# A change to a kernel

A Trainium2 kernel in Tile for eight cores. Each change is traced through the code before it is run; then its result is given, and at the end why.

## The inputs

From the reference program:

~~~python
kernel_name = 'mk_flamingo_gated_d1_seqx_r4_ab5aec'
~~~

The reference program's inputs, by name, type and shape, before any split over the cores:

~~~text
x: bfloat16 [4, 512, 512]
ctx_2048: bfloat16 [4, 1024, 512]
g_xattn: bfloat16 [1]
g_ffn: bfloat16 [1]
L0_xattn_wq: bfloat16 [512, 512]
L0_xattn_bq: bfloat16 [512]
L0_xattn_wkv: bfloat16 [1024, 512]
L0_xattn_bkv: bfloat16 [1024]
L0_xattn_wp: bfloat16 [512, 512]
L0_xattn_bp: bfloat16 [512]
L0_ffn_gate_w: bfloat16 [512, 1536]
L0_ffn_up_w: bfloat16 [512, 1536]
L0_ffn_down_w: bfloat16 [1536, 512]
L0_ffn_gate_scale: bfloat16 [1536]
L0_ffn_up_scale: bfloat16 [1536]
L0_ffn_down_scale: bfloat16 [512]
~~~

## The kernel

This version passes the check below. Lines that stand in the diff are not repeated here, as marked.

~~~python
from contextlib import ExitStack
import concourse.bass as bass
from concourse import mybir
from concourse.libnrt import PhysicalAddress, get_dma_mask_from_physical
from concourse.masks import make_identity
from concourse.replica_groups import logical_to_physical_core_id
FP = mybir.dt.float32
BF = mybir.dt.bfloat16
U16 = mybir.dt.uint16
I32 = mybir.dt.int32
ACT = mybir.ActivationFunctionType
ALU = mybir.AluOpType
AX = mybir.AxisListType
PSUM = bass.MemoryType.PSUM
SUM_LO, SUM_HI = 1e-20, 1e25
MAGIC = 12582912.0
SCALE = 1.0 / (32.0 ** 0.5)
ALL8 = ("core_a", "core_b", "hbm")
BATCH = ("core_a", "core_b")
def input_shard_spec():
    return {
        "x": (BATCH, "hbm", None),
        "ctx_2048": (BATCH, "hbm", None),
        "L0_xattn_wq": ("hbm", None),
        "L0_xattn_bq": ("hbm",),
        "L0_xattn_wp": (ALL8, None),
        "L0_ffn_gate_w": (BATCH, "hbm"),
        "L0_ffn_up_w": (BATCH, "hbm"),
        "L0_ffn_down_w": (None, ALL8),
        "L0_ffn_gate_scale": ("hbm",),
        "L0_ffn_up_scale": ("hbm",),
        "L0_ffn_down_scale": (ALL8,),
    }
def _phys(arm, r):
    return logical_to_physical_core_id(arm.logical - arm.logical % 8 + r, arm.node_id_4)
def _target(arm, r):
    ph = _phys(arm, r)
    pa = PhysicalAddress.from_phys(ph, node_id=arm.node_id_4)
    return dict(
        pid=pa.pnc,
        routing_id=pa.rid,
        dma_engine_mask=get_dma_mask_from_physical(arm.pa.phys, ph),
    )
def _count(arm, src, dst):
    return bin(get_dma_mask_from_physical(_phys(arm, src), _phys(arm, dst))).count("1")
def kernel(tc, ins, outs):
    nc = tc.nc
    out = outs[0]
    V, S, G, T = nc.vector, nc.scalar, nc.gpsimd, nc.tensor
    POOL = mybir.EngineType.Pool
    with ExitStack() as st:
        sb = st.enter_context(tc.tile_pool(name="sb", bufs=1))
        wk = st.enter_context(tc.tile_pool(name="wk", bufs=2))
        pp = st.enter_context(tc.tile_pool(name="pp", bufs=4))
        ps = st.enter_context(tc.tile_pool(name="ps", bufs=1, space=PSUM))
        def s_tile():
            return ps.tile([128, 2, 512], FP, tag="s", bufs=2, name="s")
        def b_tile(dt=FP):
            return ps.tile([128, 512] if dt == FP else [128, 1024], dt, tag="b", bufs=3, name="b")
        ctx_sb = sb.tile([128, 4, 512], BF, name="ctx_sb")
        cv = ins["ctx_2048"].rearrange("a (t p) c -> p (a t) c", p=128)
# ... lines 62 to 103 stand in the diff
        ident = sb.tile([128, 128], BF, name="ident")
# ... lines 105 to 127 stand in the diff
        land2 = [sb.tile([128, 8, 512], BF, name=f"land2{t}") for t in range(2)]
        bad1 = sb.tile([1, 16], FP, name="bad1")
# ... lines 130 to 140 stand in the diff
                cc.remote_dma(dst[:], src[:], remote_sem=sem, **_target(arm, me ^ 1))
                cc.wait_inc(sem, _count(arm, me ^ 1, me), acquire=[dst[:]])
        def transpose4(dst, src_blocks, copier):
            n = src_blocks[0].shape[0]
            p = b_tile(BF)
            for k in range(4):
                T.transpose(p[:, k * n:(k + 1) * n], src_blocks[k], ident[:n, :n])
            copier(dst, p[:, 0:4 * n].rearrange("p (k n) -> p k n", k=4))
        def vcopy(o, i):
            V.tensor_copy(o, i)
        def acopy(o, i):
            S.activation(o, i, ACT.Copy)
        def ctx_tile(t):
            transpose4(ctxS[:, :, t * 128:(t + 1) * 128], [ctx_sb[:, t, k * 128:(k + 1) * 128] for k in range(4)], acopy)
        def ln_stats(src, tag):
            stt = wk.tile([128, 6], FP, name=f"st{tag}", tag="bnst")
            V.bn_stats(stt[:], src)
            mv = sb.tile([128, 2], FP, name=f"mv{tag}")
            V.bn_aggr(mv[:], stt[:])
            ve = sb.tile([128, 1], FP, name=f"ve{tag}")
            V.tensor_scalar(ve[:], mv[:, 1:2], 1e-5, None, op0=ALU.add)
# ... lines 162 to 184 stand in the diff
            iv = sb.tile([128, 1], FP, name=f"iv{t}")
            V.reciprocal(iv[:], sx[:])
# ... lines 187 to 210 stand in the diff
        G.memset(vS[:, :, :, 32:33], 1.0)
        def ctx_rhs(half, k):
            return (ctxS, ctxR)[half][:, k, :]
        def k_proj(j, half, act):
            p = b_tile()
            for k in range(4):
                T.matmul(p[:], wkvT[:, k, j * 128:(j + 1) * 128], ctx_rhs(half, k), start=(k == 0), stop=(k == 3))
            o = kT[j][:, half * 512:(half + 1) * 512]
            if act:
                S.activation(o, p[:], ACT.Identity, bias=bkf[:, j:j + 1])
            else:
                V.tensor_scalar(o, p[:], bkf[:, j:j + 1], None, op0=ALU.add)
        def q_proj(j, slot):
            src = (xT[0], xR[0], xR[1], xT[1])[slot]
            p = b_tile()
# ... lines 226 to 256 stand in the diff
            V.tensor_scalar(sw[:], am[:], 1.0 / 127.0, 1e-8, op0=ALU.mult, op1=ALU.max)
            iv = sb.tile([64, 1], FP, name="wpiv")
# ... lines 259 to 272 stand in the diff
            sl, hp, half = tiles[n]
            j, r0 = hp // 2, (hp % 2) * 64
            s = s_tile()
            for kk in range(4):
                for hh in range(2):
                    r = r0 + 32 * hh
                    T.matmul(s[:, hh, kk * 128:(kk + 1) * 128],
                             kT[j][r:r + 32, half * 512 + kk * 128: half * 512 + (kk + 1) * 128],
                             qT[j][r:r + 32, sl, :], start=True, stop=True, tile_position=(r, 0))
            s_of[n] = s
        def ex(n):
# ... lines 284 to 294 stand in the diff
                    T.matmul(op[:, hd, :], p[:, hh, kk * 128:(kk + 1) * 128], vS[:, half * 4 + kk, hd, :],
                             start=(n % 8 == 0 and hh == 0 and kk == 0), stop=(half == 1 and kk == 3), skip_group_check=True)
        sums = sb.tile([128, 4, 8], FP, name="sums")
        def check_sums():
            ok = sb.tile([128, 32], FP, name="ok")
            fl = sums[:].rearrange("p s h -> p (s h)")
            V.tensor_scalar(ok[:], fl, SUM_LO, None, op0=ALU.is_ge)
            V.scalar_tensor_tensor(ok[:], fl, SUM_HI, ok[:], op0=ALU.is_le, op1=ALU.mult)
            okm = sb.tile([128, 1], FP, name="okm")
# ... lines 304 to 313 stand in the diff
            tot = sb.tile([1, 1], FP, name="tot")
            V.tensor_reduce(tot[:], bad8[:], axis=AX.XY, op=ALU.add)
# ... lines 316 to 332 stand in the diff
                    G.tensor_copy(wpr[:, 2 * i + e, :].rearrange("p (r o) -> p r o", r=8), src[:, :, bass.ds(off, 64)])
        def block(t, own, other, dst, tail, v=""):
            am2 = sb.tile([128, 2], FP, name=f"oam2{v or t}")
            V.tensor_reduce(am2[:, 1:2], other[:], axis=AX.X, op=ALU.max, apply_absolute_value=True)
            V.tensor_reduce(am2[:, 0:1], own[:], axis=AX.X, op=ALU.max, apply_absolute_value=True)
            so = sb.tile([128, 1], FP, name=f"so{v or t}")
            V.tensor_tensor(so[:], am2[:, 0:1], am2[:, 1:2], op=ALU.max)
            V.tensor_scalar(so[:], so[:], 1.0 / 127.0, 1e-8, op0=ALU.mult, op1=ALU.max)
            iv = sb.tile([128, 1], FP, name=f"oiv{v or t}")
            V.reciprocal(iv[:], so[:])
            oq = wk.tile([128, 512], BF, name="oq", tag="xd")
# ... lines 344 to 370 stand in the diff
                tt = wk.tile([128, 512], FP, name="tt", tag="qb")
                V.scalar_tensor_tensor(tt[:], th[:], 1.0, gp, op0=ALU.add, op1=ALU.mult)
                V.tensor_tensor(fu[:, g * 4:(g + 1) * 4, :].rearrange("p c n -> p (c n)"), up, tt[:], op=ALU.mult)
            for g in range(3):
                if tail:
                    s = s_tile()
                    pw = (s[:, 0, :], s[:, 1, :])
                else:
                    pw = (b_tile()[:], b_tile()[:])
                for w, base in ((0, 0), (1, 768)):
                    for c4 in range(4):
# ... lines 382 to 496 stand in the diff
                for half in range(2):
                    T.matmul(s[:, half, :], qT[j][r:r + 32, sl, :], kT[j][r:r + 32, half * 512:(half + 1) * 512],
                             start=True, stop=True, tile_position=(r, 0))
                mx = wk.tile([128, 1], FP, name="mx", tag="mx")
                V.tensor_reduce(mx[:], s[:], axis=AX.XY, op=ALU.max)
                V.tensor_scalar(mx[:], mx[:], -SCALE, None, op0=ALU.mult)
                p = pp.tile([128, 2, 512], BF, name="p", tag="p")
                S.activation(p[:], s[:], ACT.Exp, bias=mx[:], scale=SCALE)
                tp = b_tile(BF)
                for kc in range(8):
                    T.transpose(tp[:, kc * 128:(kc + 1) * 128], p[:, kc // 4, (kc % 4) * 128:(kc % 4 + 1) * 128], ident[:])
                pT = pp.tile([128, 8, 128], BF, name="pT", tag="p")
                V.tensor_copy(pT[:].rearrange("p k q -> p (k q)"), tp[:])
                for kc in range(8):
                    T.matmul(op[:, hd, :], pT[:, kc, :], vS[:, kc, hd, :], start=(kc == 0 and hd == 0), stop=(kc == 7),
# ... lines 512 to 519 stand in the diff
            pair_send(oR2[0], oS2[0], s_p0)
            exact(2, oS2[1][:])
            pair_send(oR2[1], oS2[1], s_p1)
            exact(0, own0[:])
            exact(3, own1[:])
# ... lines 525 to 529 stand in the diff
~~~

## The check

Each version is built for the chip and then run in the instruction-level simulator with its race detector on. The run must end, and the outputs must be finite and agree with the reference within bounds. A version can fail by a data race, a semaphore race, a deadlock, NaN or inf, wrong values, a read of memory that it has not written, or a refusal by the build. The simulator fills memory that was never written with NaN and refuses most reads of bytes that still belong to an earlier tile. Tile gives a tile its slot at its first write; tiles of one tag take their slots in the order in which the code first writes them, while other ready work may be reordered; a deadlock over slots is found when the kernel is built. The race detector takes semaphore waits and drains, with what follows from them, as order. Queue order serves between TensorE's matmuls and transposes, except in the row-tile case below; on another engine it does not order a compute instruction's write after an earlier compute instruction's read, whatever the distance. It also counts as data races, when nothing orders them, two engines on one PSUM bank and 32-partition quadrant, reads included; two matmuls from different row tiles of one tiling mode into one bank and quadrant; and two Pool instructions in which different Q7 cores both read or both write the same 16 partitions, the cores being counted from each operand's start partition. A wait on an engine's compute instruction covers its earlier compute instructions. Most reads of SBUF or PSUM bytes last written under another tensor's name are refused, padding included.

## Change 1, to the kernel above

~~~diff
--- before.py
+++ after.py
@@ -62,42 +62,46 @@
         x_sb = sb.tile([128, 2, 512], BF, name="x_sb")
         xv = ins["x"].rearrange("a (t p) c -> p (a t) c", p=128)
         wq_sb = sb.tile([128, 2, 512], BF, name="wq_sb")
-        wkv_sb = sb.tile([128, 4, 512], BF, name="wkv_sb")
+        wkv_sb = sb.tile([128, 4, 512], BF, name="wkv_sb", tag="wkv_sb")
         S.dma_start(out=ctx_sb[:, 0:2], in_=cv[:, 0:2])
         nc.sync.dma_start(out=x_sb[:, 0], in_=xv[:, 0])
-        nc.sync.dma_start(out=wq_sb[:], in_=ins["L0_xattn_wq"].rearrange("(t p) c -> p t c", p=128))
+        wqv = ins["L0_xattn_wq"].rearrange("(t p) c -> p t c", p=128)
+        nc.sync.dma_start(out=wq_sb[:, 0], in_=wqv[:, 0])
         S.dma_start(out=ctx_sb[:, 2:4], in_=cv[:, 2:4])
         spid = nc.sync.partition_id()
         h256 = (spid % 2) * 256
         wkv = ins["L0_xattn_wkv"]
-        nc.sync.dma_start(out=wkv_sb[:, 0:2], in_=wkv[bass.ds(h256, 256), :].rearrange("(t p) c -> p t c", p=128))
-        nc.sync.dma_start(out=x_sb[:, 1], in_=xv[:, 1])
-        nc.sync.dma_start(out=wkv_sb[:, 2:4], in_=wkv[bass.ds(h256 + 512, 256), :].rearrange("(t p) c -> p t c", p=128))
+        bkv = ins["L0_xattn_bkv"]
         bk_sb = sb.tile([128, 2], BF, name="bk_sb")
-        bkv = ins["L0_xattn_bkv"]
         bq_sb = sb.tile([128, 2], BF, name="bq_sb")
         bv_b = sb.tile([128, 256], BF, name="bv_b")
         bp_b = sb.tile([128, 512], BF, name="bp_b")
         g_b = sb.tile([128, 2], BF, name="g_b")
+        wp_sb = sb.tile([64, 512], BF, name="wp_sb")
+        gud = sb.tile([128, 2304], BF, name="gud")
+        sc_b = sb.tile([128, 1600], BF, name="sc_b")
+        nc.sync.dma_start(out=wkv_sb[:, 0:2], in_=wkv[bass.ds(h256, 256), :].rearrange("(t p) c -> p t c", p=128))
+        nc.sync.dma_start(out=bk_sb[:], in_=bkv[bass.ds(h256, 256)].rearrange("(t p) -> p t", p=128))
         nc.sync.dma_start(out=bq_sb[:], in_=ins["L0_xattn_bq"].rearrange("(t p) -> p t", p=128))
-        nc.sync.dma_start(out=bk_sb[:], in_=bkv[bass.ds(h256, 256)].rearrange("(t p) -> p t", p=128))
-        nc.sync.dma_start(out=bv_b[:], in_=bkv[bass.ds(h256 + 512, 256)].partition_broadcast(128))
-        wp_sb = sb.tile([64, 512], BF, name="wp_sb")
-        nc.sync.dma_start(out=wp_sb[:], in_=ins["L0_xattn_wp"][:, :])
-        gud = sb.tile([128, 2304], BF, name="gud")
+        nc.sync.dma_start(out=wq_sb[:, 1], in_=wqv[:, 1])
+        nc.sync.dma_start(out=wkv_sb[:, 2:4], in_=wkv[bass.ds(h256 + 512, 256), :].rearrange("(t p) c -> p t c", p=128))
+        nc.sync.dma_start(out=x_sb[:, 1], in_=xv[:, 1])
         nc.sync.dma_start(out=gud[:, 0:768], in_=ins["L0_ffn_gate_w"][:, :])
         nc.sync.dma_start(out=gud[:, 768:1536], in_=ins["L0_ffn_up_w"][:, :])
+        nc.sync.dma_start(out=sc_b[:, 0:768], in_=ins["L0_ffn_gate_scale"][:].partition_broadcast(128))
+        nc.sync.dma_start(out=sc_b[:, 768:1536], in_=ins["L0_ffn_up_scale"][:].partition_broadcast(128))
+        nc.sync.dma_start(out=wp_sb[:], in_=ins["L0_xattn_wp"][:, :])
         nc.sync.dma_start(out=gud[:, 1536:2304].rearrange("p (c o) -> p c o", c=12),
                           in_=ins["L0_ffn_down_w"].rearrange("(c p) o -> p c o", p=128))
-        sc_b = sb.tile([128, 1600], BF, name="sc_b")
-        nc.sync.dma_start(out=sc_b[:, 0:768], in_=ins["L0_ffn_gate_scale"][:].partition_broadcast(128))
-        nc.sync.dma_start(out=sc_b[:, 768:1536], in_=ins["L0_ffn_up_scale"][:].partition_broadcast(128))
         nc.sync.dma_start(out=sc_b[:, 1536:1600], in_=ins["L0_ffn_down_scale"][:].partition_broadcast(128))
+        nc.sync.dma_start(out=g_b[:, 1:2], in_=ins["g_ffn"][:].partition_broadcast(128))
+        nc.sync.dma_start(out=g_b[:, 0:1], in_=ins["g_xattn"][:].partition_broadcast(128))
+        nc.sync.dma_start(out=bv_b[:], in_=bkv[bass.ds(h256 + 512, 256)].partition_broadcast(128))
         nc.sync.dma_start(out=bp_b[:], in_=ins["L0_xattn_bp"][:].partition_broadcast(128))
-        nc.sync.dma_start(out=g_b[:, 0:1], in_=ins["g_xattn"][:].partition_broadcast(128))
-        nc.sync.dma_start(out=g_b[:, 1:2], in_=ins["g_ffn"][:].partition_broadcast(128))
-        ms = tc.manual_schedule(engines={mybir.EngineType.PE, mybir.EngineType.Activation})
+        ms = tc.manual_schedule(engines={mybir.EngineType.PE, mybir.EngineType.Activation, mybir.EngineType.DVE})
         ms.__enter__()
+        junk = sb.tile([128, 512], BF, name="junk")
+        V.memset(junk[:], 1.0)
         warm = sb.tile([128, 1], FP, name="warm")
         V.memset(warm[:], 0.0)
         S.activation(warm[:], warm[:], ACT.Tanh)
@@ -105,23 +109,28 @@
         make_identity(nc, ident[:])
         ones = sb.tile([128, 1], BF, name="ones")
         V.memset(ones[:], 1.0)
+        magic = sb.tile([128, 1], FP, name="magic")
+        V.memset(magic[:], MAGIC)
         mhalf = sb.tile([128, 1], FP, name="mhalf")
         V.memset(mhalf[:], -0.5)
         tg = sb.tile([128, 2], FP, name="tg")
         bkf = sb.tile([128, 2], FP, name="bkf")
         bqf = sb.tile([128, 2], FP, name="bqf")
-        G.tensor_copy(bkf[:], bk_sb[:])
-        G.tensor_copy(bqf[:], bq_sb[:])
         ctxS = sb.tile([128, 4, 512], BF, name="ctxS")
         ctxR = sb.tile([128, 4, 512], BF, name="ctxR")
         xT = [sb.tile([128, 4, 128], BF, name=f"xT{t}") for t in range(2)]
         xR = [sb.tile([128, 4, 128], BF, name=f"xR{t}") for t in range(2)]
-        pay = sb.tile([128, 2560], BF, name="pay")
-        allw = sb.tile([128, 8, 2560], BF, name="allw")
+        payp = sb.tile([128, 4, 64], BF, name="payp")
+        payg = sb.tile([128, 1536], BF, name="payg")
+        payd = sb.tile([128, 12, 64], BF, name="payd")
+        allp = sb.tile([128, 8, 256], BF, name="allp")
+        allg = sb.tile([128, 8, 1536], BF, name="allg")
+        alld = sb.tile([128, 8, 768], BF, name="alld")
         oS = [sb.tile([128, 256], BF, name=f"oS{t}") for t in range(2)]
         oR = [sb.tile([128, 256], BF, name=f"oR{t}") for t in range(2)]
         fin = [sb.tile([128, 512], BF, name=f"fin{t}") for t in range(2)]
-        land = [sb.tile([128, 8, 512], BF, name=f"land{t}") for t in range(2)]
+        land0 = sb.tile([128, 8, 512], BF, name="land0")
+        land1 = [sb.tile([128, 8, 256], BF, name=f"land1{t}") for t in range(2)]
         oS2 = [sb.tile([128, 256], BF, name=f"oS2{t}") for t in range(2)]
         oR2 = [sb.tile([128, 256], BF, name=f"oR2{t}") for t in range(2)]
         fin2 = [sb.tile([128, 512], BF, name=f"fin2{t}") for t in range(2)]
@@ -130,11 +139,12 @@
         bad8 = sb.tile([1, 8, 16], FP, name="bad8")
         cc = st.enter_context(tc.collective(
             replica_groups=[list(range(8))],
-            shared_outs=[ctxR[:], xR[0][:], xR[1][:], allw[:], oR[0][:], oR[1][:], land[0][:], land[1][:],
+            shared_outs=[ctxR[:], xR[0][:], xR[1][:], allp[:], allg[:], alld[:], oR[0][:], oR[1][:],
+                         land0[:], land1[0][:], land1[1][:],
                          bad8[:], oR2[0][:], oR2[1][:], land2[0][:], land2[1][:]],
-            sems=13,
+            sems=16,
         ))
-        s_c, s_x0, s_x1, s_w, s_o0, s_o1, s_f0, s_f1, s_bad, s_p0, s_p1, s_g0, s_g1 = cc.sems
+        s_c, s_x0, s_x1, s_wp, s_wg, s_wd, s_o0, s_o1, s_f0, s_f1, s_f2, s_bad, s_p0, s_p1, s_g0, s_g1 = cc.sems
         def pair_send(dst, src, sem):
             for arm in tc.SwitchCoreId([POOL]):
                 me = arm.logical % 8
@@ -162,23 +172,30 @@
             rstd = sb.tile([128, 1], FP, name=f"rstd{tag}")
             G.tensor_tensor(rstd[:], ve[:], mhalf[:], op=ALU.pow)
             return mv[:, 0:1], rstd
-        def quant(dst, src, scl, sx):
+        def quant(dst, src, scl, sx, first=None, rest=None):
+            rest = rest or V
+            n, w = src.shape[0], src.shape[1]
             a = wk.tile([128, 512], FP, name="qa", tag="qa")
-            n = src.shape[0]
-            w = src.shape[1]
-            V.tensor_scalar(a[:n, :w], src, scl, 127.0, op0=ALU.mult, op1=ALU.min)
+            if first is S:
+                S.activation(a[:n, :w], src, ACT.Identity, bias=magic[:n], scale=scl)
+            else:
+                V.tensor_scalar(a[:n, :w], src, scl, MAGIC, op0=ALU.mult, op1=ALU.add)
             b = wk.tile([128, 512], FP, name="qb", tag="qb")
-            V.tensor_scalar(b[:n, :w], a[:n, :w], -127.0, MAGIC, op0=ALU.max, op1=ALU.add)
+            rest.tensor_scalar(b[:n, :w], a[:n, :w], MAGIC + 127.0, MAGIC - 127.0, op0=ALU.min, op1=ALU.max)
             if sx is None:
-                V.tensor_scalar(dst, b[:n, :w], MAGIC, None, op0=ALU.subtract)
+                rest.tensor_scalar(dst, b[:n, :w], MAGIC, None, op0=ALU.subtract)
             else:
-                V.tensor_scalar(dst, b[:n, :w], MAGIC, sx, op0=ALU.subtract, op1=ALU.mult)
-        def x_tile(t):
+                rest.tensor_scalar(dst, b[:n, :w], MAGIC, sx, op0=ALU.subtract, op1=ALU.mult)
+        xst = {}
+        def x_stats(t):
             mean, rstd = ln_stats(x_sb[:, t], f"x{t}")
             xc = wk.tile([128, 512], FP, name="xc", tag="xc")
             V.tensor_scalar(xc[:], x_sb[:, t], mean, None, op0=ALU.subtract)
             am = sb.tile([128, 1], FP, name=f"am{t}")
             V.tensor_reduce(am[:], xc[:], axis=AX.X, op=ALU.max, apply_absolute_value=True)
+            xst[t] = rstd, xc, am
+        def x_quant(t):
+            rstd, xc, am = xst[t]
             sx = sb.tile([128, 1], FP, name=f"sx{t}")
             V.tensor_scalar(sx[:], am[:], rstd[:], 1.0 / 127.0, op0=ALU.mult, op1=ALU.mult)
             V.tensor_scalar(sx[:], sx[:], 1e-8, None, op0=ALU.max)
@@ -187,24 +204,30 @@
             V.tensor_scalar(iv[:], iv[:], rstd[:], None, op0=ALU.mult)
             xd = wk.tile([128, 512], BF, name="xd", tag="xd")
             quant(xd[:], xc[:], iv[:], sx[:])
-            transpose4(xT[t][:], [xd[:, k * 128:(k + 1) * 128] for k in range(4)], vcopy)
+            xst[t] = xd
+        def x_out(t):
+            transpose4(xT[t][:], [xst[t][:, k * 128:(k + 1) * 128] for k in range(4)], vcopy)
             pair_send(xR[t], xT[t], (s_x0, s_x1)[t])
         wqT = sb.tile([128, 4, 256], BF, name="wqT")
-        wqs = []
-        def wq_tile(j):
+        wqs, wqi, wqd = [], [], []
+        def wq_stats(j):
             am = sb.tile([128, 1], FP, name=f"wam{j}")
             V.tensor_reduce(am[:], wq_sb[:, j], axis=AX.X, op=ALU.max, apply_absolute_value=True)
             sw = sb.tile([128, 1], FP, name=f"wqs{j}")
             V.tensor_scalar(sw[:], am[:], 1.0 / 127.0, 1e-8, op0=ALU.mult, op1=ALU.max)
             iv = sb.tile([128, 1], FP, name=f"wiv{j}")
             V.reciprocal(iv[:], sw[:])
-            wd = wk.tile([128, 512], BF, name="wd", tag="xd")
-            quant(wd[:], wq_sb[:, j], iv[:], None)
-            transpose4(wqT[:, :, j * 128:(j + 1) * 128], [wd[:, k * 128:(k + 1) * 128] for k in range(4)], vcopy)
             wqs.append(sw)
+            wqi.append(iv)
+        def wq_quant(j, rest):
+            wd = sb.tile([128, 512], BF, name=f"wd{j}")
+            quant(wd[:], wq_sb[:, j], wqi[j][:], None, S, rest)
+            wqd.append(wd)
+        def wq_out(j):
+            transpose4(wqT[:, :, j * 128:(j + 1) * 128], [wqd[j][:, k * 128:(k + 1) * 128] for k in range(4)], vcopy)
         wkvT = sb.tile([128, 4, 512], BF, name="wkvT")
-        def wkv_tile(t):
-            transpose4(wkvT[:, :, t * 128:(t + 1) * 128], [wkv_sb[:, t, k * 128:(k + 1) * 128] for k in range(4)], acopy)
+        def wkv_tile(t, copier):
+            transpose4(wkvT[:, :, t * 128:(t + 1) * 128], [wkv_sb[:, t, k * 128:(k + 1) * 128] for k in range(4)], copier)
         kT = [sb.tile([128, 1024], BF, name=f"kT{j}") for j in range(2)]
         qT = [sb.tile([128, 4, 128], BF, name=f"qT{j}") for j in range(2)]
         vS = sb.tile([128, 8, 8, 33], BF, name="vS")
@@ -226,31 +249,50 @@
             for k in range(4):
                 T.matmul(p[:, 0:128], wqT[:, k, j * 128:(j + 1) * 128], src[:, k, :], start=(k == 0), stop=(k == 3))
             V.tensor_scalar(qT[j][:, slot, :], p[:, 0:128], wqs[j][:], bqf[:, j:j + 1], op0=ALU.mult, op1=ALU.add)
-        def v_proj(kc):
-            half, kk = kc // 4, kc % 4
+        def v_proj(kp, act):
             p = b_tile()
-            for k in range(4):
-                T.matmul(p[:, 0:256], ctx_rhs(half, k)[:, kk * 128:(kk + 1) * 128], wkvT[:, k, 256:512], start=(k == 0), stop=(k == 3))
-            V.tensor_tensor(vS[:, kc, :, 0:32], p[:, 0:256].rearrange("p (h d) -> p h d", h=8),
-                            bv_b[:].rearrange("p (h d) -> p h d", h=8), op=ALU.add)
-        def prep_weights():
+            for i in range(2):
+                half, kk = kp // 2, (kp % 2) * 2 + i
+                for k in range(4):
+                    T.matmul(p[:, i * 256:(i + 1) * 256], ctx_rhs(half, k)[:, kk * 128:(kk + 1) * 128], wkvT[:, k, 256:512],
+                             start=(k == 0), stop=(k == 3))
+            o = vS[:, 2 * kp:2 * kp + 2, :, 0:32]
+            i = p[:].rearrange("p (c h d) -> p c h d", c=2, h=8)
+            if act:
+                S.activation(o, i, ACT.Copy)
+            else:
+                V.tensor_copy(o, i)
+        def prep_exp():
             eb = sb.tile([128, 2304], U16, name="eb")
-            V.tensor_scalar(eb[:], gud[:].bitcast(U16), 0x7F80, None, op0=ALU.bitwise_and)
             em = eb[:].bitcast(BF)
-            V.tensor_scalar(em, em, 2.0 ** -6, 1.5 * 2.0 ** 20, op0=ALU.max, op1=ALU.mult)
-            for lo, hi in ((0, 768), (768, 1536), (1536, 2304)):
-                E = V if lo == 0 else G
-                t1 = wk.tile([128, 768], FP, name="t1", tag="t1")
-                E.tensor_tensor(t1[:], gud[:, lo:hi], em[:, lo:hi], op=ALU.add)
-                t2 = wk.tile([128, 768], FP, name="t2", tag="t2")
-                E.tensor_tensor(t2[:], t1[:], em[:, lo:hi], op=ALU.subtract)
-                if lo < 1536:
-                    E.tensor_tensor(pay[:, lo:hi], t2[:], sc_b[:, lo:hi], op=ALU.mult)
-                else:
-                    ds2 = sb.tile([128, 64], FP, name="ds2")
-                    V.tensor_scalar(ds2[:], sc_b[:, 1536:1600], tg[:, 1:2], 0.5, op0=ALU.mult, op1=ALU.mult)
-                    G.tensor_tensor(pay[:, lo:hi].rearrange("p (k i) -> p k i", k=12), t2[:].rearrange("p (k i) -> p k i", k=12),
-                                    ds2[:].unsqueeze(1).broadcast_to([128, 12, 64]), op=ALU.mult)
+            for lo, hi in ((0, 1536), (1536, 2304)):
+                V.tensor_scalar(eb[:, lo:hi], gud[:, lo:hi].bitcast(U16), 0x7F80, None, op0=ALU.bitwise_and)
+                V.tensor_scalar(em[:, lo:hi], em[:, lo:hi], 2.0 ** -6, 1.5 * 2.0 ** 20, op0=ALU.max, op1=ALU.mult)
+                yield
+            xst["em"] = em
+        def round_e4m3(E, lo, hi):
+            em = xst["em"]
+            t1 = wk.tile([128, 768], FP, name="t1", tag="t1")
+            E.tensor_tensor(t1[:], gud[:, lo:hi], em[:, lo:hi], op=ALU.add)
+            t2 = wk.tile([128, 768], FP, name="t2", tag="t2")
+            E.tensor_tensor(t2[:], t1[:], em[:, lo:hi], op=ALU.subtract)
+            return t2
+        def bcast(dst, src, sem):
+            inc = cc.remote_dma_broadcast_einops(dst[:], src, remote_sem=sem, repeat="R p f -> S p R f")
+            cc.wait_inc(sem, inc, acquire=[dst[:]])
+        def prep_gate_up():
+            for E, lo in ((V, 0), (G, 768)):
+                t2 = round_e4m3(E, lo, lo + 768)
+                E.tensor_tensor(payg[:, lo:lo + 768], t2[:], sc_b[:, lo:lo + 768], op=ALU.mult)
+            bcast(allg, payg[:], s_wg)
+        def prep_down():
+            t2 = round_e4m3(G, 1536, 2304)
+            ds2 = sb.tile([128, 64], FP, name="ds2")
+            V.tensor_scalar(ds2[:], sc_b[:, 1536:1600], tg[:, 1:2], 0.5, op0=ALU.mult, op1=ALU.mult)
+            G.tensor_tensor(payd[:], t2[:].rearrange("p (k i) -> p k i", k=12),
+                            ds2[:].unsqueeze(1).broadcast_to([128, 12, 64]), op=ALU.mult)
+            bcast(alld, payd[:].rearrange("p k i -> p (k i)"), s_wd)
+        def prep_wp():
             am = sb.tile([64, 1], FP, name="wpam")
             V.tensor_reduce(am[:], wp_sb[:], axis=AX.X, op=ALU.max, apply_absolute_value=True)
             sw = sb.tile([64, 1], FP, name="wps")
@@ -259,14 +301,15 @@
             V.reciprocal(iv[:], sw[:])
             wd = wk.tile([128, 512], BF, name="wd", tag="xd")
             quant(wd[:64], wp_sb[:], iv[:], sw[:])
-            transpose4(pay[:, 2304:2560].rearrange("p (k n) -> p k n", k=4), [wd[:64, k * 128:(k + 1) * 128] for k in range(4)], vcopy)
-            inc = cc.remote_dma_broadcast_einops(allw[:], pay[:], remote_sem=s_w, repeat="R p f -> S p R f")
-            cc.wait_inc(s_w, inc, acquire=[allw[:]])
+            yield 0
+            transpose4(payp[:], [wd[:64, k * 128:(k + 1) * 128] for k in range(4)], vcopy)
+            bcast(allp, payp[:].rearrange("p k n -> p (k n)"), s_wp)
+            yield 256
         def gate_w(k, c, base):
             o = base + (c % 6) * 128
-            return allw[:, 2 * k + c // 6, o:o + 128]
-        def down_w(c):
-            return allw[:, :, 1536 + c * 64: 1536 + (c + 1) * 64]
+            return allg[:, 2 * k + c // 6, o:o + 128]
+        def down_w(c, r0, r1):
+            return alld[:, r0:r1, c * 64:(c + 1) * 64]
         tiles = [(sl, hp, half) for sl in range(4) for half in range(2) for hp in range(4)]
         s_of, p_of, o_of = {}, {}, {}
         def qk(n):
@@ -284,11 +327,24 @@
             p = pp.tile([128, 2, 512], BF, name="p", tag="p")
             S.activation(p[:], s_of.pop(n)[:], ACT.Exp, scale=SCALE)
             p_of[n] = p
+        def o_tile():
+            return ps.tile([128, 512], FP, tag="o", bufs=1, name="o")
+        def o_view(t):
+            return t[:, 0:264].rearrange("p (h d) -> p h d", h=8)
+        def dummy(t, cols, start=False):
+            while cols > 0:
+                T.matmul(t[:, 384:512], junk[:, 0:128], junk[:, 128:256], start=start, stop=True, skip_group_check=True)
+                cols -= 128
+        def scale_rows(dst, op, rc):
+            t = wk.tile([128, 256], FP, name="on", tag="on")
+            V.tensor_tensor(t[:].rearrange("p (h d) -> p h d", h=8), op[:, :, 0:32],
+                            rc[:].unsqueeze(2).broadcast_to([128, 8, 32]), op=ALU.mult)
+            V.tensor_tensor(dst, t[:], bv_b[:], op=ALU.add)
         def pv(n):
             sl, hp, half = tiles[n]
             if n % 8 == 0:
-                o_of[sl] = ps.tile([128, 8, 33], FP, tag="o", bufs=1, name="o")
-            op, p = o_of[sl], p_of.pop(n)
+                o_of[sl] = o_tile()
+            op, p = o_view(o_of[sl]), p_of.pop(n)
             for hh in range(2):
                 for kk in range(4):
                     hd = hp * 2 + hh
@@ -304,10 +360,10 @@
             V.tensor_reduce(okm[:], ok[:], axis=AX.X, op=ALU.min)
             bad = sb.tile([128, 1], BF, name="bad")
             V.tensor_scalar(bad[:], okm[:], -1.0, 1.0, op0=ALU.mult, op1=ALU.add)
-            pc = ps.tile([128, 8, 33], FP, tag="o", bufs=1, name="o")
-            T.matmul(pc[0:1, 0, 0:1], bad[:], ones[:], start=True, stop=True)
+            pc = o_tile()
+            T.matmul(pc[0:1, 0:1], bad[:], ones[:], start=True, stop=True)
             V.memset(bad1[:], 0.0)
-            V.tensor_copy(bad1[:, 0:1], pc[0:1, 0, 0:1])
+            V.tensor_copy(bad1[:, 0:1], pc[0:1, 0:1])
             inc = cc.remote_dma_broadcast_einops(bad8[:], bad1[:], remote_sem=s_bad, repeat="R p f -> S p R f")
             cc.wait_inc(s_bad, inc, acquire=[bad8[:]])
             nbad = sb.tile([1, 1], I32, name="nbad")
@@ -316,17 +372,17 @@
             V.tensor_copy(nbad[:], tot[:])
             return nbad
         def norm(sl, dst):
-            op = o_of[sl]
+            op = o_view(o_of[sl])
             V.tensor_copy(sums[:, sl, :], op[:, :, 32])
             rc = wk.tile([128, 8], FP, name="rc", tag="rc")
-            V.reciprocal(rc[:], op[:, :, 32])
-            V.tensor_tensor(dst.rearrange("p (h d) -> p h d", h=8), op[:, :, 0:32],
-                            rc[:].unsqueeze(2).broadcast_to([128, 8, 32]), op=ALU.mult)
-        wpr = sb.tile([128, 4, 512], BF, name="wpr")
+            V.reciprocal(rc[:], sums[:, sl, :])
+            scale_rows(dst, op, rc)
+        wr = {}
         def wp_rel():
             gp = G.partition_id()
+            wpr = wr[0] = sb.tile([128, 4, 512], BF, name="wpr", tag="wkv_sb")
             hh = (gp % 2) * 128
-            src = allw[:, :, 2304:2560]
+            src = allp
             for i in range(2):
                 for e in range(2):
                     off = (hh + e * 64) if i == 0 else (128 - hh + e * 64)
@@ -344,27 +400,30 @@
             quant(oq[:, 0:256], own[:], iv[:], None)
             quant(oq[:, 256:512], other[:], iv[:], None)
             V.tensor_scalar(so[:], so[:], tg[:, 0:1], None, op0=ALU.mult)
-            yield
-            oT = sb.tile([128, 4, 128], BF, name=f"oT{v or t}")
+            for _ in range(3):
+                yield 0
+            oT = sb.tile([128, 4, 128], BF, name=f"oT{v or t}", tag=f"oT{0 if v else t}")
             transpose4(oT[:], [oq[:, k * 128:(k + 1) * 128] for k in range(4)], vcopy)
-            yield
-            yield
+            yield 512
+            yield 0
             p = b_tile()
             for k in range(4):
-                T.matmul(p[:], oT[:, k, :], wpr[:, k, :], start=(k == 0), stop=(k == 3))
-            x1 = sb.tile([128, 512], FP, name=f"x1{v or t}")
+                T.matmul(p[:], oT[:, k, :], wr[0][:, k, :], start=(k == 0), stop=(k == 3))
+                if k == 1:
+                    yield 1024
+            x1 = sb.tile([128, 512], FP, name=f"x1{v or t}", tag=f"x1{0 if v else t}")
             V.scalar_tensor_tensor(x1[:], p[:], so[:], xb[t][:], op0=ALU.mult, op1=ALU.add)
             mean, rstd = ln_stats(x1[:], f"f{v or t}")
             xn = wk.tile([128, 512], BF, name="xn", tag="xd")
             V.tensor_scalar(xn[:], x1[:], mean, rstd[:], op0=ALU.subtract, op1=ALU.mult)
-            yield
-            yield
-            yield
-            xnT = sb.tile([128, 4, 128], BF, name=f"xnT{v or t}")
+            yield 1024
+            for _ in range(3):
+                yield 0
+            xnT = sb.tile([128, 4, 128], BF, name=f"xnT{v or t}", tag=f"xnT{0 if v else t}")
             transpose4(xnT[:], [xn[:, k * 128:(k + 1) * 128] for k in range(4)], vcopy)
-            yield
-            fu = sb.tile([128, 12, 128], BF, name=f"fu{v or t}")
-            pend = []
+            yield 512
+            yield 0
+            fu = sb.tile([128, 12, 128], BF, name=f"fu{v or t}", tag=f"fu{0 if v else t}")
             def act(g, gp, up):
                 th = wk.tile([128, 512], FP, name="th", tag="qa")
                 S.activation(th[:], gp, ACT.Tanh, scale=0.5)
@@ -382,115 +441,171 @@
                         for k in range(4):
                             T.matmul(pw[w][:, c4 * 128:(c4 + 1) * 128], gate_w(k, g * 4 + c4, base), xnT[:, k, :],
                                      start=(k == 0), stop=(k == 3))
-                        yield
-                act(g, *pw)
+                        if w and c4 == 3:
+                            act(g, *pw)
+                        yield 512
             p = b_tile()
-            for c in range(12):
-                T.matmul(p[:], fu[:, c, :], down_w(c), start=(c == 0), stop=(c == 11))
-                if c % 2:
-                    yield
-            V.tensor_tensor(dst[:], p[:], x1[:], op=ALU.add)
-        def final_send(land, fin, t, sem):
+            nh = 2 if tail else 1
+            for h in range(nh):
+                cols = slice(h * 512 // nh, (h + 1) * 512 // nh)
+                for c in range(12):
+                    T.matmul(p[:, cols], fu[:, c, :], down_w(c, h * 8 // nh, (h + 1) * 8 // nh), start=(c == 0), stop=(c == 11))
+                    if c < 11:
+                        yield 512 // nh
+                V.tensor_tensor(dst[:, cols], p[:, cols], x1[:, cols], op=ALU.add)
+                yield 1
+        def final_send(land, src, sem):
             for arm in tc.SwitchCoreId([POOL]):
                 me = arm.logical % 8
-                cc.remote_dma(land[t][:, me, :], fin[t][:], remote_sem=sem, **_target(arm, 0))
+                cc.remote_dma(land[:, me, :], src, remote_sem=sem, **_target(arm, 0))
                 if me == 0:
-                    cc.wait_inc(sem, sum(_count(arm, r, 0) for r in range(8)), acquire=[land[t][:]])
-        def store(land, t):
+                    cc.wait_inc(sem, sum(_count(arm, r, 0) for r in range(8)), acquire=[land[:]])
+        def store(land, t, cols):
             with tc.If(spid == 0):
                 for hb in range(2):
-                    nc.sync.dma_start(out=out.rearrange("b (h q p) c -> q h p b c", h=2, q=2)[t, hb],
-                                      in_=land[t][:].rearrange("p (b h) c -> h p b c", h=2)[hb])
+                    nc.sync.dma_start(out=out.rearrange("b (h q p) c -> q h p b c", h=2, q=2)[t, hb][:, :, cols],
+                                      in_=land[:].rearrange("p (b h) c -> h p b c", h=2)[hb])
         own0 = sb.tile([128, 256], BF, name="own0")
         own1 = sb.tile([128, 256], BF, name="own1")
         xb = []
+        def run(gens, budget):
+            done = 0
+            while gens and done < budget:
+                c = next(gens[0], None)
+                if c is None:
+                    gens.pop(0)
+                elif c == 0:
+                    break
+                else:
+                    done += c
+            return done
+        wt = o_tile()
+        dummy(wt, 1920, True)
         ctx_tile(0)
         ctx_tile(1)
-        x_tile(0)
+        x_stats(0)
+        wq_stats(0)
         ctx_tile(2)
         ctx_tile(3)
         pair_send(ctxR, ctxS, s_c)
-        wq_tile(0)
-        wkv_tile(0)
-        wkv_tile(1)
-        wq_tile(1)
+        wq_quant(0, G)
+        wkv_tile(0, acopy)
+        x_quant(0)
+        V.tensor_copy(bkf[:], bk_sb[:])
+        V.tensor_copy(bqf[:], bq_sb[:])
+        dummy(wt, 512, True)
         k_proj(0, 0, True)
+        wkv_tile(1, acopy)
+        k_proj(1, 0, True)
+        wq_out(0)
+        x_out(0)
+        dummy(wt, 256, True)
         q_proj(0, 0)
-        k_proj(1, 0, True)
-        q_proj(1, 0)
+        wq_stats(1)
+        wq_quant(1, V)
         qk(0)
         qk(1)
-        wkv_tile(2)
-        wkv_tile(3)
-        x_tile(1)
-        for kc in range(4):
-            v_proj(kc)
-        def startup_rest():
-            k_proj(0, 1, False)
-            yield
-            k_proj(1, 1, False)
-            yield
-            v_proj(4)
-            v_proj(5)
-            yield
-            v_proj(6)
-            v_proj(7)
-            yield
-            for slot in (1, 2, 3):
-                for j in range(2):
-                    q_proj(j, slot)
-                    yield
+        wkv_tile(2, vcopy)
+        wkv_tile(3, vcopy)
+        wq_out(1)
+        q_proj(1, 0)
         def late_consts():
             S.activation(tg[:], g_b[:], ACT.Tanh)
             for t in range(2):
                 b = sb.tile([128, 512], FP, name=f"xb{t}")
                 V.scalar_tensor_tensor(b[:], bp_b[:], tg[:, 0:1], x_sb[:, t], op0=ALU.mult, op1=ALU.add)
                 xb.append(b)
-        def pull(gen, k=1):
-            for _ in range(k):
-                if next(gen, "end") == "end":
-                    return False
-            return True
-        rest = startup_rest()
-        blk = None
-        for n in range(32):
-            ex(n)
-            if n == 0:
-                late_consts()
-                prep_weights()
+        def rest():
+            v_proj(0, False)
+            yield 1024
+            yield 0
+            v_proj(1, False)
+            yield 1024
+            k_proj(0, 1, True)
+            yield 2048
+            k_proj(1, 1, True)
+            yield 2048
+            v_proj(2, False)
+            yield 2048
+            v_proj(3, False)
+            yield 2048
+            for _ in prep_exp():
+                pass
+            prep_gate_up()
+            yield 0
+            q_proj(0, 1)
+            yield 512
+            q_proj(1, 1)
+            yield 512
+            yield from prep_wp()
+            late_consts()
+            prep_down()
+            x_stats(1)
+            yield 0
+            x_quant(1)
+            yield 0
+            yield 0
+            yield 0
+            x_out(1)
+            yield 512
+            for slot in (3, 2):
+                for j in range(2):
+                    q_proj(j, slot)
+                    yield 512
+        gens = [rest()]
+        for n in range(34):
+            if n < 32:
+                ex(n)
             if n + 2 < 32:
                 qk(n + 2)
-            pv(n)
-            if n == 7:
-                norm(0, own0[:])
-            if n == 15:
-                norm(1, oS[0][:])
-                pair_send(oR[0], oS[0], s_o0)
-                wp_rel()
-            if n == 23:
-                norm(2, oS[1][:])
-                pair_send(oR[1], oS[1], s_o1)
-            if n == 18:
-                blk = block(0, own0, oR[0], fin[0], False)
-            if blk is None:
-                pull(rest)
-            else:
-                pull(blk, 2)
+            m = n - 2
+            if n == 0:
+                run(gens, 1024)
+                run(gens, 1024)
+            if m >= 0:
+                pv(m)
+                if m == 7:
+                    norm(0, own0[:])
+                if m == 15:
+                    norm(1, oS[0][:])
+                    pair_send(oR[0], oS[0], s_o0)
+                    wp_rel()
+                if m == 18:
+                    gens.append(block(0, own0, oR[0], fin[0], False))
+                if m == 23:
+                    norm(2, oS[1][:])
+                    pair_send(oR[1], oS[1], s_o1)
+                done = run(gens, 1024)
+                if done < 512 and m % 8 != 7:
+                    dummy(o_of[tiles[m][0]], 512 - done)
         norm(3, own1[:])
-        while pull(blk):
-            pass
-        final_send(land, fin, 0, s_f0)
-        blk = block(1, own1, oR[1], fin[1], True)
-        pull(blk, 5)
-        nbad = check_sums()
-        while pull(blk):
-            pass
-        store(land, 0)
-        final_send(land, fin, 1, s_f1)
-        store(land, 1)
+        wt = o_tile()
+        last = [block(1, own1, oR[1], fin[1], True)]
+        step = 0
+        while last:
+            c = next(last[0], None)
+            if c is None:
+                break
+            if c == 0:
+                if gens:
+                    run(gens, 2048)
+                else:
+                    dummy(wt, 768, True)
+            if not gens and not step:
+                step = 1
+                final_send(land0, fin[0][:], s_f0)
+                nbad = check_sums()
+                wt = o_tile()
+            if c == 1 and step == 1:
+                step = 2
+                final_send(land1[0], fin[1][:, 0:256], s_f1)
+        store(land0, 0, slice(0, 512))
+        final_send(land1[1], fin[1][:, 256:512], s_f2)
+        store(land1[0], 1, slice(0, 256))
+        store(land1[1], 1, slice(256, 512))
         ms.__exit__(None, None, None)
         def exact(sl, dst):
-            op = ps.tile([128, 8, 33], FP, tag="o", bufs=1, name="o")
+            op = o_view(o_tile())
             for hd in range(8):
                 j, r = hd // 4, (hd % 4) * 32
                 s = s_tile()
@@ -512,8 +627,7 @@
                              skip_group_check=True)
             rc = wk.tile([128, 8], FP, name="rc", tag="rc")
             V.reciprocal(rc[:], op[:, :, 32])
-            V.tensor_tensor(dst.rearrange("p (h d) -> p h d", h=8), op[:, :, 0:32],
-                            rc[:].unsqueeze(2).broadcast_to([128, 8, 32]), op=ALU.mult)
+            scale_rows(dst, op, rc)
         flag = nc.values_load(nbad[0:1, 0:1], min_val=0, max_val=1024)
         with tc.If(flag > 0):
             exact(1, oS2[0][:])
@@ -525,5 +639,5 @@
             for t, own, sem in ((0, own0, s_g0), (1, own1, s_g1)):
                 for _ in block(t, own, oR2[t], fin2[t], True, "x"):
                     pass
-                final_send(land2, fin2, t, sem)
-                store(land2, t)
+                final_send(land2[t], fin2[t][:], sem)
+                store(land2[t], t, slice(0, 512))
~~~

### Trace

**Step 1. The hunks in order.**
- Loads: `wkv_sb` gets tag "wkv_sb". The sync DMAs are reordered and `wq_sb` is split into two loads. DVE joins the manual schedule, and `junk` is added.
- Constants and buffers: `magic` is added. `pay`/`allw` become `payp/payg/payd` and `allp/allg/alld`. `land` becomes `land0` and `land1[0..1]`. There are 16 semaphores.
- `quant`: clamps after adding MAGIC, and may start on ScalarE and finish on another engine. `x_tile` and `wq_tile` are cut into parts.
- `v_proj(kp, act)`: two chunks per PSUM tile, with the bias moved into `scale_rows`.
- `prep_weights`: split into exponent, gate/up, down and wp parts with three broadcasts.
- PSUM tag "o" becomes a full bank `[128, 512]`, with `dummy` matmuls in columns 384:512.
- `wpr` takes tag "wkv_sb". `block` yields column counts, and the tail down projection has two halves.
- Main loop: 34 trips, `pv` lagging by two, background work from `rest()` through `run(gens, budget)`.
- End: `last` is interleaved with `gens`, with three final sends. `exact` uses the new views.

**Step 2. DMA loads and the shared tag.** Does every loaded piece still have a writer? `wq_sb[:, 0]` and `wq_sb[:, 1]` both have loads. `wkv_sb` 0:2 and 2:4, `x_sb` 0 and 1, `gud`'s three thirds and `sc_b`'s three ranges are all present. `wpr` is `[128, 4, 512]` BF, the same size as `wkv_sb`. `wkv_sb`'s last readers are `wkv_tile(2, vcopy)` and `wkv_tile(3, vcopy)`, before the loop, and `wpr` is first written at m = 15. `G.tensor_copy(wpr[:, 2 * i + e, :]...` covers all four indices, so no byte of `wkv_sb` is read through `wpr`.

**Step 3. `quant`.** `first is S` gives `a = src*scl + MAGIC` with `bias=magic[:n]`, written by `V.memset(magic[:], MAGIC)`. The clamp to MAGIC ± 127 follows, then the subtraction. With `rest=G` all operands are SBUF tiles, so the GpSimd ban on PSUM is not touched. Slots `qa` and `qb` have two buffers each and are consumed inside the call.

**Step 4. PSUM banks.** "s" holds 2 × 2 banks, "b" holds 3 and "o" holds 1, which is 8 of 8. In the loop `dummy(o_of[...], 512 - done)` uses start=False, after the `pv` whose first matmul had start=True. The Trainium skill (PSUM page) says that this clears the bits of the whole bank on the written quadrants, so columns 384:512 are first overwritten and later added to. Nothing reads them. `m % 8 != 7` keeps dummies off a tile already under `norm`.

**Step 5. The loop's background order, by hand.** `run` calls `next(gens[0])`, breaks on 0 and stops once `done >= budget`.
- n = 0: `ex(0)`, `qk(2)`, then two runs. The first executes `v_proj(0, False)` and gets 1024, so it stops. The second resumes at once into `yield 0` and breaks. `v_proj(1, False)` has not been traced.
- n = 1: `ex(1)`, `qk(3)`. m = -1, so nothing is run, because `done = run(gens, 1024)` stands inside `if m >= 0`.
- n = 2: `ex(2)`, `qk(4)`, then `pv(0)`, and only then the run that traces `v_proj(1)`.
- n = 3: m = 1, where the run traces `k_proj(0, 1, True)`.

**Step 6. What does `qk(4)` read?** `tiles` is built with sl outermost, then half, then hp, so `tiles[4]` is sl 0, hp 0, half 1. It reads `kT[j][r:r + 32, half * 512 + kk * 128: ...]` with j = 0, that is `kT[0]` columns 512:1024. Those columns are written only by `k_proj(0, 1, ...)`: `o = kT[j][:, half * 512:(half + 1) * 512]`. Before the loop only `k_proj(0, 0, True)` and `k_proj(1, 0, True)` were issued. `k_proj(0, 1, True)` comes at m = 1, which is n = 3, one trip after `qk(4)`.

Could the scheduler repair this? Dependencies follow traced order, so the later write becomes a write after a read and is held behind `qk(4)`. PE is also in the manual schedule. The read meets bytes that no instruction has written. The old code pulled `k_proj(0, 1, False)` at n = 0, before `qk(4)`.

**Step 7. What does `pv(0)` read?** It has half 0 and kk 0..3, so `vS[:, 0..3, hd, :]`. `v_proj(0)` writes `vS[:, 0:2, :, 0:32]`, and the memset writes only column 32. Chunks 2 and 3 come from `v_proj(1)`, traced after `pv(0)` in the same trip. This is a second unwritten read, and it feeds heads 0 and 1 of slice 0.

**Step 8. Further trips of the same pattern.** At m = 2 the run traces `k_proj(1, 1)`, at m = 3 `v_proj(2)`, and at m = 4 `v_proj(3)`. `pv(4)` at m = 4 needs `vS` chunks 4..7 and precedes `v_proj(3)`. `q_proj(0, 1)` and `q_proj(1, 1)` arrive at m = 6 (n = 8), while `qk(8)`, of slice 1, is traced at n = 6 and reads `qT[0][r:r + 32, 1, :]`. For slice 2, `qk(16)` at n = 14 precedes `q_proj(0, 2)` at m = 13 (n = 15). The lag is systematic.

**Step 9. Does the ending trace completely?** `rest` empties at m = 14. Block 0 enters at m = 18 and by m = 31 has done 8 of 24 gate/up yields. Left are 16 + 11 of 512 and one yield of 1. `last` offers eight `c == 0` points of 2048, four yields each. Six take 24. The seventh takes three of 512, the 1, and then None, which pops it. So `step` becomes 1 before the tail's first `yield 1`, and `nbad` is defined. Tag "b" needs at most two tiles held by block 0 plus one of `last`, within bufs=3.

**Step 10. Weighing.** Loads, shared tags, banks and the ending hold in the printed lines; the SBUF total is not formed here. The fault first met is `qk(4)` at n = 2, reading `kT[0][:, 512:1024]` before any write, on every schedule; `pv(0)` follows with `vS` chunks 2 and 3. `kT[0]` already owns its slot through half 0, so the build may well let it through, and the simulator then meets never-written bytes. If it reports only the NaN produced, the same cause shows as NaN. The forecast is a failure by a read of unwritten memory.

Verdict before the run: it reads memory that it has not written, or goes out of bounds (chance of passing: 4 in 100).

### Result

The version read memory that it had not written, or went out of bounds.

~~~text
concourse.bass_interp.WorkerFailure: Worker process crashed during simulation: 1 (exit code 1), 3 (exit code 1), 5 (exit code 1), 6 (exit code 1), 7 (exit code 1)
Worker 1 raised RuntimeError: Attempt to read data for sbuf tensor kT0_198 (id: 60) accessed memory that's uninitialized
(The other workers' errors are in this exception's `raised`, and on stderr.)
~~~

## Trying a fix

Steps 6 to 8 found this fault: kT0_198 is `kT[0]`, whose half 1 `qk(4)` reads at n = 2 before `k_proj(0, 1, True)`. A repair has to bring the background work forward far enough for `pv(0)`, `qk(8)` and `qk(16)` as well.

~~~diff
--- before.py
+++ after.py
@@ -560,5 +560,8 @@
                 qk(n + 2)
             m = n - 2
+            if n == 1:
+                run(gens, 4096)
             if n == 0:
+                run(gens, 1024)
                 run(gens, 1024)
                 run(gens, 1024)
~~~

Trip 0 now traces `v_proj(0)` and `v_proj(1)`, trip 1 both half 1 `k_proj` calls. Then `v_proj(3)` falls at n = 3, slot 1 at n = 5 and slot 2 by n = 13, ahead of `pv(4)` and the `qk` calls at n = 6 and 14. No more than one `b` tile is held at a time there. Block 0 still enters at m = 18. A fault hidden behind the crash, in the sends or the ending, is the remaining risk. Chance of passing: 83 in 100.

The patched version passed the check.

The simulated run met no read of unwritten bytes; the patched version was not run on a chip. The patch cures the fault by putting each producer ahead of its first reader. It gives up some of the pacing: trip 0 traces two `v_proj` calls and trip 1 both `k_proj` calls for half 1, although `qk(6)` needs `k_proj(1, 1, True)` only at n = 4. No further place shows the slip.

## Why change 1 failed

The deciding rule comes from the code and the check: bytes that a matmul reads must be written by an instruction traced before it, since dependencies follow traced order.

Before the change, `v_proj` for chunks 0 to 3 stood ahead of the loop, and `pull(rest)` ran on every trip from n = 0 to n = 17, so each later producer was traced before its first reader.

A chip would be harmed: the scores would use whatever those SBUF bytes held, with the real keys arriving later.

The trace in hindsight. Step 6, with the trip count of step 5, decided it, and both hold. The recount of step 8 holds too. In the patched version `v_proj(1, False)` comes at n = 0 before `pv(0)`, `v_proj(3, False)` at n = 3 before `pv(4)`, slot 1 of `q_proj` at n = 5 before `qk(8)`, and slot 2 by n = 13 before `qk(16)`. The result settles step 10's doubt whether the build lets the read through. The printed message shows one worker's error, so it does not confirm the `vS` and `qT` reads. With the patch `rest` empties at m = 11 instead of step 9's m = 14, but block 0 still enters at m = 18, so the rest of step 9's account is unaffected, and the passing run agrees with it.

To carry over. When a change moves producers into a generator paced by a column budget, list the trip that traces each producer beside the trip that traces its first reader, counting every `yield 0` and every trip that runs nothing.
